# A change to a kernel

A Trainium2 kernel in raw Bass. Each change is traced through the code before it is run; then its result is given, and at the end why.

## The inputs

The reference program's inputs, by name, type and shape:

~~~text
x: float32 [8, 256, 128]
itok_B_0_7: int32 [8]
itok_B_0_3: int32 [8]
L0_cond_wi: float32 [512, 128]
L0_cond_wo: float32 [128, 512]
L0_cond_common_wi_a: float32 [16, 128]
L0_cond_common_wi_b: float32 [512, 16]
L0_cond_common_wo_a: float32 [16, 512]
L0_cond_common_wo_b: float32 [128, 16]
L0_cond_experts_wi_a: float32 [8, 16, 128]
L0_cond_experts_wi_b: float32 [8, 512, 16]
L0_cond_experts_wo_a: float32 [8, 16, 512]
L0_cond_experts_wo_b: float32 [8, 128, 16]
L0_ffn_Wg: float32 [4, 128, 4]
L0_ffn_bg: float32 [4, 4]
L0_ffn_W1: float32 [4, 128, 512]
L0_ffn_b1: float32 [4, 512]
L0_ffn_W2: float32 [4, 512, 128]
L0_ffn_b2: float32 [4, 128]
L1_cond_lora_A: float32 [4, 16, 128]
L1_cond_lora_B: float32 [4, 128, 16]
L1_cond_lang_embed: float32 [4, 128]
L1_ffn_w1_w: float32 [512, 128]
L1_ffn_w1_s: float32 [512]
L1_ffn_w2_w: float32 [512, 128]
L1_ffn_w2_s: float32 [512]
L1_ffn_h1_w: float32 [512, 512]
L1_ffn_h1_s: float32 [512]
L1_ffn_h2_w: float32 [512, 512]
L1_ffn_h2_s: float32 [512]
L1_ffn_w3_w: float32 [128, 512]
L1_ffn_w3_s: float32 [128]
~~~

## The kernel

This version passes the check below. Parts that the changes do not touch are left out, as marked.

~~~python
from contextlib import ExitStack
import concourse.bass as bass
from concourse import mybir
ACT = mybir.ActivationFunctionType
ALU = mybir.AluOpType
AX_X = mybir.AxisListType.X
F32 = mybir.dt.float32
F32R = mybir.dt.float32r
I32 = mybir.dt.int32
P = 128
BATCHES, SEQ, D = 8, 256, 128
TOKENS = BATCHES * SEQ
CHUNK = 512
CHUNKS = TOKENS // CHUNK
PER_CHUNK = CHUNK // SEQ
F = 512
FC = F // P
RANK = 16
LORA_EXPERTS, LANGS = 8, 4
# ... lines 20 to 26 stand in the diff
MOE_AT = {0: [0], 1: [1], 2: [2], 3: [3], 4: [4], 5: [5], 6: [6, 7]}
FFN_PIECES = 3 + 2 * FC
WARM = 11
RING = 6
MOE_PIECES = 2 * EXPERTS * F // F
V_B1, V_B2, V_S1, V_S2, V_H1, V_H2, V_S3, V_WG = 0, 16, 20, 24, 28, 32, 36, 37
V_N = V_WG + ROUNDS * EXPERTS
MERGES = 2 * BATCHES + 2
Y_COND = BATCHES
Y_MOE = Y_COND + ROUNDS * STEPS
ADD0 = 2
# ... lines 38 to 44 stand in the diff
             + [(H1, 0, 0), (PROJECT, CHUNKS - 1, 0), (H1, 0, 1), (GATED, CHUNKS - 1, 0), (GATED, CHUNKS - 1, 1),
                (H1, 0, 2), (GATED, CHUNKS - 1, 2), (GATED, CHUNKS - 1, 3), (H1, 0, 3)]
# ... lines 47 to 53 left out
SLOTS = 5
# ... lines 55 to 58 left out
def adaln_ffn(nc, x_t, batch_ids, cond_base, lora_all, lang_lora, lang_embed,
              moe_w, vecs, gate_bias, ffn_w, out_t):
    ctx = ExitStack()
    with ctx:
        def sb(name, shape, dt):
            return ctx.enter_context(nc.sbuf_tensor(name, shape, dt))
        def sem(name):
            return ctx.enter_context(nc.semaphore(name))
        x0 = sb("x0", [P, CHUNKS, CHUNK], F32)
        cur = sb("cur", [P, CHUNKS, CHUNK], F32)
        xhi = sb("xhi", [P, CHUNKS, CHUNK], F32R)
        xlo = sb("xlo", [P, CHUNKS, CHUNK], F32R)
        moe_hi = sb("moe_hi", [P, 2, EXPERTS * F], F32R)
        moe_lo = sb("moe_lo", [P, 2, EXPERTS * F], F32R)
        ffn_hi = sb("ffn_hi", [P, FFN_PIECES, F], F32R)
# ... lines 74 to 81 stand in the diff
        stage = sb("stage", [P, RING * F], F32)
        vec = sb("vec", [P, V_N], F32)
        low_max = sb("low_max", [P, FFN_PIECES], F32)
# ... lines 85 to 110 stand in the diff
        lang_f = [at.rearrange("p h (b n) -> p (h b) n", n=2 * D) for at in (act_out[:, 0, :, :], prod[:])]
        merged = act_out[:, 1, :, :]
        mer_hi = ffn_hi[:, 0:2 * AHEAD, :].rearrange("p (b m) f -> p b m f", m=2)
        mer_lo = ffn_lo[:, 0:2 * AHEAD, :].rearrange("p (b m) f -> p b m f", m=2)
        moe_raw = cw_all[:].rearrange("p s e t -> p s (e t)")
        silu = stage[:, 0:FC * CHUNK].rearrange("p (f t) -> p f t", t=CHUNK)
        ffn_raw = stage[:].rearrange("p (i f) -> p i f", f=F)
        bank = ctx.enter_context(nc.psum_tensor("bank", [P, 8, CHUNK], F32))
        MERGE, GATE, LAST = 6, 7, 3
        x_in = [sem(f"x_in{c}") for c in range(CHUNKS)]
        ids_in, base_in, lang_in, small_in = (sem(n) for n in ("ids_in", "base_in", "lang_in", "small_in"))
        lora_in = [sem(f"lora_in{b}") for b in range(BATCHES)]
        moe_in = [sem(f"moe_in{i}") for i in range(4)]
        ffn_in = [sem(f"ffn_in{i}") for i in range(2)]
        const_done = sem("const_done")
# ... lines 126 to 132 left out
        cond_cur, cond_xhi = sem("cond_cur"), sem("cond_xhi")
        h_done = sem("h_done")
        g_done = sem("g_done")
        hi_done, lo_done = sem("hi_done"), sem("lo_done")
        y_done = sem("y_done")
        prod_done = sem("prod_done")
        add_done = sem("add_done")
# ... lines 140 to 148 stand in the diff
        proj_done, z_hi = sem("proj_done"), sem("z_hi")
        evac_done = sem("evac_done")
        gated_done, silu_done = sem("gated_done"), sem("silu_done")
        unit_done = sem("unit_done")
        o_done, gelu_done = sem("o_done"), sem("gelu_done")
        low_done = [sem(f"low_done{i}") for i in range(2)]
        out_done = sem("out_done")
# ... lines 156 to 160 left out
        def project_bank(c):
            return LAST if c == CHUNKS - 1 else GATE
        def gated_bank(c, f):
            return (0, 2, 6, 4)[f] if c < CHUNKS - 1 else FC + 2 * (f % 2)
        def out_bank(c):
# ... lines 166 to 175 stand in the diff
        def _(sp):
            sp.dma_start(ids[:], batch_ids).then_inc(ids_in, 16)
            sp.dma_start(x0[:, 0, :], x_t[:, 0:CHUNK]).then_inc(x_in[0], 16)
            sp.dma_start(base, cond_base).then_inc(base_in, 16)
            sp.wait_ge(ids_in, 16)
            for b in range(BATCHES):
                e = sp.value_load(ids[0:1, b:b + 1], min_val=0, max_val=LORA_EXPERTS - 1)
                sp.dma_start(lora[lora_rows(b), b // 4, :],
                             lora_all[bass.ds(e, 1), :, :].rearrange("e r n -> (e r) n")).then_inc(lora_in[b], 16)
                if b % 2 == 1 and b // 2 + 1 < CHUNKS:
# ... lines 186 to 203 stand in the diff
                sp.dma_start(cw_all[:, slot, :, :].rearrange("p e t -> p (e t)"),
                             cw_dram[slot:slot + 1, :].to_broadcast([P, EXPERTS * CHUNK])).then_inc(cw_ready[slot], 16)
            for slot in range(2):
                store_gate(slot, slot + 1, None, 16 * slot + 16)
            sp.wait_ge(moe_lo_done, MOE_PIECES)
            for slot in range(2):
                broadcast_gate(slot)
            with sp.Fori(1, ROUNDS * CHUNKS // 2) as pair:
# ... lines 212 to 219 stand in the diff
                sp.wait_ge(evac_done, Z_ALL + c + 1)
                sp.dma_start(out_t[:, c * CHUNK:(c + 1) * CHUNK], x0[:, c, :]).then_inc(out_done, 16)
# ... lines 222 to 234 stand in the diff
                for m in range(2 * b + 5 if b >= 0 else 0, min(2 * b + 7, 2 * BATCHES)):
                    pool.wait_ge(mer_hi_done, m + 1)
                    pool.tensor_tensor(mer_lo[:, m // 2 % AHEAD, m % 2, :], merged[:, m % 2, :],
                                       mer_hi[:, m // 2 % AHEAD, m % 2, :].bitcast(F32), ALU.subtract)\
                        .then_inc(mer_lo_done, 1)
                for i in MOE_AT.get(b, ()):
                    piece = slice((i % EXPERTS) * F, (i % EXPERTS + 1) * F)
                    pool.wait_ge(moe_hi_done, i + 1)
# ... lines 243 to 272 stand in the diff
            def product(out, w_hi, w_lo, r_hi, r_lo, start, stop):
                pe.matmul(out, w_hi, r_hi, start=start, stop=False)
                mm = pe.matmul(out, w_hi, r_lo, start=False, stop=stop and w_lo is None)
# ... lines 276 to 302 left out
            def cond_hidden(b):
# ... lines 304 to 308 left out
                for f in range(FC):
                    w = slice(f * P, (f + 1) * P)
                    mm = product(bank[:, 2 * (b % 2) + f // 2, (f % 2) * SEQ:(f % 2 + 1) * SEQ],
# ... lines 312 to 314 left out
            def cond_out(b):
# ... lines 316 to 318 left out
                if c >= 2 and b % PER_CHUNK == 0:
                    pe.wait_ge(xs_done, c - 1)
                for fc in range(FC):
                    w = slice(fc * D, (fc + 1) * D)
                    r = slice((fc % 2) * SEQ, (fc % 2 + 1) * SEQ)
# ... lines 324 to 340 stand in the diff
                    pe.wait_ge(xs_done, CHUNKS * rnd + c + 1)
# ... lines 342 to 347 left out
            def expert_out(n, s):
                e = s % EXPERTS
                pe.wait_ge(add_done, n + 1)
                for fc in range(FC):
# ... lines 352 to 354 left out
                    mm = product(bank[:, 4 + s % 2, :], moe_hi[:, 1, w], moe_lo[:, 1, w],
                                 hid_hi[:, s % 2, fc, :], hid_lo[:, s % 2, fc, :], fc == 0, fc == FC - 1)
                mm.then_inc(y_done, 1)
# ... lines 358 to 364 stand in the diff
                else:
                    pe.wait_ge(unit_done, FC * (c - 1) + LAST // 2 + 1)
                for j in range(PER_CHUNK):
                    b, t = PER_CHUNK * c + j, slice(j * SEQ, (j + 1) * SEQ)
                    mm = product(bank[:, project_bank(c), t], lang_hi[:, b, :], lang_lo[:, b, :], xhi[:, c, t], xlo[:, c, t],
                                 True, True)
                mm.then_inc(proj_done, 1)
            def round_steps(rnd, last):
                for s in range(STEPS):
                    n = STEPS * rnd + s
                    if s < STEPS - 1:
                        expert_in(n + 1, s + 1, rnd)
                    elif not last:
                        expert_in(n + 1, 0, rnd + 1)
# ... lines 379 to 407 stand in the diff
            merge(EARLY - 1)
            for b in range(BATCHES):
# ... lines 410 to 417 stand in the diff
                if b % 2 == 0 and c >= 0:
# ... lines 419 to 433 stand in the diff
            def gated(c, f, w_lo):
                at = gated_bank(c, f)
                if c == 0:
                    if f == 0:
                        pe.wait_ge(evac_done, Z_ALL - 2)
                    if f < 2:
                        pe.wait_ge(g_done, FC * (ROUNDS * STEPS - 1) + 2 * f + 2)
# ... lines 441 to 452 left out
            def contract(out, piece, w, t, w_lo):
                for i in range(FC):
                    if i % 2 == 0:
# ... lines 456 to 462 stand in the diff
                at = wide_at(kind, c)
                if at == 0:
# ... lines 465 to 473 left out
                first = 2 + FC * (kind - H1)
# ... lines 475 to 497 left out
        def _(act):
            def merged_high(m):
# ... lines 500 to 509 left out
                act.activation(mer_hi[:, b % AHEAD, m % 2, :], merged[:, m % 2, :], ACT.Copy).then_inc(mer_hi_done, 1)
# ... lines 511 to 522 stand in the diff
                    if f % 2 == 0 and not first:
                        act.wait_ge(lo_done, 2 * n + f // 2 - 1)
                    act.wait_ge(h_done, FC * n + f + 1)
                    act.activation(act_out[:, f // 2, f % 2, :], bank[:, f, :], ACT.Gelu_apprx_tanh,
                                   bias=vec[:, V_B1 + e * FC + f:V_B1 + e * FC + f + 1]).then_inc(g_done, 1)
# ... lines 528 to 533 left out
            def project_high(c):
                act.wait_ge(proj_done, c + 1)
                for j in range(PER_CHUNK):
                    b, t = PER_CHUNK * c + j, slice(j * SEQ, (j + 1) * SEQ)
                    act.activation(xhi[:, c, t], bank[:, project_bank(c), t], ACT.Identity, bias=emb[:, b:b + 1])\
                       .then_inc(z_hi, 1)
# ... lines 540 to 560 stand in the diff
                        act.activation(ffn_hi[:, s, :], ffn_raw[:, s % RING, :], ACT.Copy).then_inc(ffn_hi_done, 1)
# ... lines 562 to 567 left out
            def conditioned(c):
                act.wait_ge(y_done, PER_CHUNK * (c + 1))
                if c >= CHUNKS - 2:
# ... lines 571 to 578 stand in the diff
                half = slice((i % 2) * 2 * F, (i % 2 + 1) * 2 * F)
                act.dma_start(moe_raw[:, i // 2, half], moe_w[:, i // 2, half]).then_inc(moe_in[i], 16)
            relu_high(0)
            for b in range(BATCHES):
# ... lines 583 to 587 left out
                if b % 2 == 0 and c + 2 < CHUNKS:
                    act.wait_ge(x_in[c + 2], 16)
# ... lines 590 to 597 stand in the diff
                    piece = slice((i % EXPERTS) * F, (i % EXPERTS + 1) * F)
# ... lines 599 to 609 stand in the diff
            def high(t, pr, done, count):
# ... lines 611 to 617 stand in the diff
                if kind == PROJECT:
                    project_high(c)
                    high(hidden_at(GATED, c - 1), 1, unit_done, FC * c)
                elif kind == GATED:
# ... lines 622 to 624 left out
                    for f in range(FC):
# ... lines 626 to 628 left out
                        act.activation(silu[:, f, :], bank[:, gated_bank(c, f), :], ACT.Silu,
                                       scale=vec[:, V_S1 + f:V_S1 + f + 1]).then_inc(silu_done, 1)
# ... lines 631 to 647 left out
        def _(dve):
# ... lines 649 to 652 left out
            def merged_sum(m):
# ... lines 654 to 665 left out
                if m >= 2:
# ... lines 667 to 720 stand in the diff
                dve.wait_ge(y_done, Y_COND + n + 1)
# ... lines 722 to 739 stand in the diff
                        hidden_low(n + 1, 0)
                    if last and e == 1 and c >= 1:
# ... lines 742 to 752 stand in the diff
                                          apply_absolute_value=True).then_inc(low_max_done, 1)
                    elif last and s == FFN_PIECES + 1:
                        dve.wait_ge(low_max_done, FFN_PIECES)
                        dve.tensor_reduce(low_row[:], low_max[:], AX_X, ALU.max).then_inc(low_max_done, 1)
# ... lines 757 to 764 left out
            def project_low(c):
                dve.wait_ge(z_hi, PER_CHUNK * c + PER_CHUNK)
                for j in range(PER_CHUNK):
                    b, t = PER_CHUNK * c + j, slice(j * SEQ, (j + 1) * SEQ)
                    dve.scalar_tensor_tensor(xlo[:, c, t], bank[:, project_bank(c), t], emb[:, b:b + 1],
                                             xhi[:, c, t].bitcast(F32), ALU.add, ALU.subtract).then_inc(evac_done, 1)
            def conditioned_low(c):
                dve.wait_ge(cond_cur, c + 1)
                dve.wait_ge(cond_xhi, c + 1)
# ... lines 774 to 785 stand in the diff
                                         hid_hi[:, b % 2, 0:2, :].bitcast(F32), ALU.max, ALU.subtract)\
                   .then_inc(relu_lo, 1)
            dve.wait_ge(x_in[0], 16)
            dve.tensor_copy(xhi[:, 0, :], x0[:, 0, :]).then_inc(x0_hi, 1)
# ... lines 790 to 793 left out
            for b in range(BATCHES):
# ... lines 795 to 797 left out
                if b % 2 == 0 and c >= 0:
                    if c == 0:
                        split_gate()
# ... lines 801 to 828 stand in the diff
                    project_low(c)
                    stage_low(hidden_at(GATED, c - 1), 1)
                elif kind == W3:
                    dve.wait_ge(y_done, Y_MOE + c + 1)
                    dve.scalar_tensor_tensor(x0[:, c, :], bank[:, out_bank(c), :], vec[:, V_S3:V_S3 + 1], cur[:, c, :],
                                             ALU.mult, ALU.add).then_inc(evac_done, 1)
                else:
                    t = hidden_at(kind, c)
                    if kind == GATED:
                        for f in range(FC):
# ... lines 839 to 843 left out
                            dve.scalar_tensor_tensor(unsplit(t)[:, f, :], bank[:, gated_bank(c, f) + 1, :],
# ... lines 845 to 851 stand in the diff
                            stage_low(t, 1)
                    else:
                        for pr in range(2):
                            stage_low(t, pr)
# ... lines 856 to 893 left out
~~~

## The check

Each version is built for the chip and then run in the instruction-level simulator with its race detector on. The run must end, and the outputs must be finite and agree with the reference within bounds. A version can fail by a data race, a semaphore race, a deadlock, NaN or inf, wrong values, a read of memory that it has not written, or a refusal by the build. The simulator fills memory that was never written with NaN and refuses most reads of bytes that still belong to an earlier tile.

## Change 1, to the kernel above

~~~diff
--- before.py
+++ after.py
@@ -20,7 +20,8 @@
 COND_ALPHA = 2.0
 EXPERTS, ROUNDS = 4, 4
 STEPS = CHUNKS * EXPERTS
-BLOCKS = CHUNK // P
+SQ = 32
+BLOCKS = CHUNK // SQ
 EARLY = 6
 AHEAD = 4
 LORA_W = D + F + F + D
@@ -38,7 +39,9 @@
 ADD_MOE = ADD0 + ROUNDS * STEPS
 LO_MOE = 2 * ROUNDS * STEPS
 Z_ALL = 2 * CHUNKS
-GATE_OPS = 12
+GATE_OPS = 14
+CONSTS = 5 + EXPERTS
+GATE_HALF = 8
 GATED, H1, H2, W3, PROJECT, MIXTURE = range(6)
 FFN_UNITS = ([(GATED, 0, 0), (GATED, 0, 1), (MIXTURE, CHUNKS - 1, 0), (GATED, 0, 2), (GATED, 0, 3)]
              + [(GATED, c, f) for c in range(1, CHUNKS - 1) for f in range(FC)]
@@ -74,8 +77,8 @@
         ffn_lo = sb("ffn_lo", [P, FFN_PIECES, F], F32R)
         lang_hi = sb("lang_hi", [P, BATCHES, D], F32R)
         lang_lo = sb("lang_lo", [P, BATCHES, D], F32R)
-        hid_hi = sb("hid_hi", [P, 3, FC, CHUNK], F32R)
-        hid_lo = sb("hid_lo", [P, 3, FC, CHUNK], F32R)
+        hid_hi = sb("hid_hi", [P, 2, FC, CHUNK], F32R)
+        hid_lo = sb("hid_lo", [P, 2, FC, CHUNK], F32R)
         act_out = sb("act_out", [P, 2, 2, CHUNK], F32)
         cw_all = sb("cw_all", [P, 2, EXPERTS, CHUNK], F32)
         prod = sb("prod", [P, 2, CHUNK], F32)
@@ -85,26 +88,31 @@
         low_row = sb("low_row", [P, 1], F32)
         low_any = sb("low_any", [P, 1], F32)
         emb = sb("emb", [P, BATCHES], F32)
-        wg = sb("wg", [P, ROUNDS * 2 * EXPERTS], F32R)
-        gbias = sb("gbias", [P, ROUNDS * EXPERTS], F32)
+        gbias = sb("gbias", [SQ, ROUNDS * EXPERTS], F32)
+        wg_raw = sb("wg_raw", [P, ROUNDS, SQ], F32)
+        wg = sb("wg", [P, ROUNDS, SQ], F32R)
+        wg_now = sb("wg_now", [P, SQ], F32R)
         ids = sb("ids", [1, 2 * BATCHES], I32)
-        ident = sb("ident", [P, P], F32)
-        upper = sb("upper", [P, EXPERTS, EXPERTS], F32)
-        need = sb("need", [P, EXPERTS], F32)
-        logit = sb("logit", [P, BLOCKS, EXPERTS], F32)
-        beats = sb("beats", [P, BLOCKS, EXPERTS, EXPERTS], F32)
-        beats_up = sb("beats_up", [P, BLOCKS, EXPERTS, EXPERTS], F32)
-        net = sb("net", [P, BLOCKS, EXPERTS, EXPERTS], F32)
-        wins = sb("wins", [P, BLOCKS, EXPERTS], F32)
-        chosen = sb("chosen", [P, BLOCKS, EXPERTS], F32)
-        top = sb("top", [P, BLOCKS], F32)
-        below = sb("below", [P, BLOCKS, EXPERTS], F32)
-        below_ch = sb("below_ch", [P, BLOCKS, EXPERTS], F32)
-        second = sb("second", [P, BLOCKS], F32)
-        half_gap = sb("half_gap", [P, BLOCKS, EXPERTS], F32)
-        tanh_gap = sb("tanh_gap", [P, BLOCKS, EXPERTS], F32)
-        cw_tok = sb("cw_tok", [P, EXPERTS, BLOCKS], F32)
-        cw_row = sb("cw_row", [EXPERTS * BLOCKS, P], F32)
+        blank = sb("blank", [P, P], F32)
+        upper = sb("upper", [SQ, EXPERTS, EXPERTS], F32)
+        need = sb("need", [SQ, EXPERTS], F32)
+        turned = sb("turned", [SQ, BLOCKS, SQ], F32)
+        logit_lo = sb("logit_lo", [SQ, BLOCKS, EXPERTS], F32)
+        logit = sb("logit", [SQ, BLOCKS, EXPERTS], F32)
+        beats = sb("beats", [SQ, BLOCKS, EXPERTS, EXPERTS], F32)
+        beats_up = sb("beats_up", [SQ, BLOCKS, EXPERTS, EXPERTS], F32)
+        net = sb("net", [SQ, BLOCKS, EXPERTS, EXPERTS], F32)
+        wins = sb("wins", [SQ, BLOCKS, EXPERTS], F32)
+        chosen = sb("chosen", [SQ, BLOCKS, EXPERTS], F32)
+        half_chosen = sb("half_chosen", [SQ, BLOCKS, EXPERTS], F32)
+        top = sb("top", [SQ, BLOCKS], F32)
+        below = sb("below", [SQ, BLOCKS, EXPERTS], F32)
+        below_ch = sb("below_ch", [SQ, BLOCKS, EXPERTS], F32)
+        second = sb("second", [SQ, BLOCKS], F32)
+        half_gap = sb("half_gap", [SQ, BLOCKS, EXPERTS], F32)
+        tanh_gap = sb("tanh_gap", [SQ, BLOCKS, EXPERTS], F32)
+        cw_tok = sb("cw_tok", [SQ, BLOCKS, SQ], F32)
+        cw_row = sb("cw_row", [SQ, CHUNK], F32)
         cw_dram = nc.dram_tensor("cw_dram", [2, EXPERTS * CHUNK], F32).ap()
         base = cur[:, CHUNKS - 2:CHUNKS, :]
         lora = stage[:, 0:2 * LORA_W].rearrange("p (h n) -> p h n", h=2)
@@ -140,9 +148,8 @@
         res_done = sem("res_done")
         xhi_done, xs_done = sem("xhi_done"), sem("xs_done")
         logit_done, gate_step, tanh_done = sem("logit_done"), sem("gate_step"), sem("tanh_done")
-        wg_hi, wg_done = sem("wg_hi"), sem("wg_done")
-        cw_done, cw_turned, cw_copied, cw_stored = (
-            sem(n) for n in ("cw_done", "cw_turned", "cw_copied", "cw_stored"))
+        wg_step, wg_done = sem("wg_step"), sem("wg_done")
+        cw_done, cw_turned, cw_stored = (sem(n) for n in ("cw_done", "cw_turned", "cw_stored"))
         cw_ready = [sem(f"cw_ready{i}") for i in range(2)]
         ffn_hi_done, ffn_lo_done = sem("ffn_hi_done"), sem("ffn_lo_done")
         low_max_done, low_any_done = sem("low_max_done"), sem("low_any_done")
@@ -166,10 +173,14 @@
             return FC - 1 + FC * (c % 2)
         def unsplit(t):
             return cw_all[:, t % 2, :, :] if t < CHUNKS else act_out[:].rearrange("p a b t -> p (a b) t")
-        def l1_hidden(parts, mixture, t):
-            if t % SLOTS < 3:
-                return parts[:, t % SLOTS, :, :]
-            return mixture[:, t % SLOTS - 3, :].rearrange("p (i t) -> p i t", t=CHUNK)
+        def l1_hidden(hidden, mixture, x, t):
+            if t % SLOTS < 2:
+                return hidden[:, t % SLOTS, :, :]
+            return x if t % SLOTS == 4 else mixture[:, t % SLOTS - 2, :].rearrange("p (i t) -> p i t", t=CHUNK)
+        def l1_hi(t):
+            return l1_hidden(hid_hi, moe_hi, xhi, t)
+        def l1_lo(t):
+            return l1_hidden(hid_lo, moe_lo, xlo, t)
         def batch_cols(b):
             return slice(SEQ * (b % PER_CHUNK), SEQ * (b % PER_CHUNK) + SEQ)
         @block.sync
@@ -186,18 +197,19 @@
                     c = b // 2 + 1
                     sp.dma_start(x0[:, c, :], x_t[:, c * CHUNK:(c + 1) * CHUNK]).then_inc(x_in[c], 16)
             sp.dma_start(vec[:], vecs).then_inc(small_in, 16)
-            sp.dma_start(gbias[:], gate_bias.to_broadcast([P, ROUNDS * EXPERTS])).then_inc(small_in, 16)
+            sp.dma_start(gbias[:], gate_bias.to_broadcast([SQ, ROUNDS * EXPERTS])).then_inc(small_in, 16)
             for b in range(BATCHES):
                 e = sp.value_load(ids[0:1, BATCHES + b:BATCHES + b + 1], min_val=0, max_val=LANGS - 1)
                 sp.dma_start(lang_f[b // 4][0:RANK, b % 4, :],
                              lang_lora[bass.ds(e, 1), :, :].rearrange("e r n -> (e r) n")).then_inc(lang_in, 16)
                 sp.dma_start(emb[:, b:b + 1],
                              lang_embed[bass.ds(e, 1), :].rearrange("e d -> d e")).then_inc(lang_in, 16)
-            def store_gate(slot, copied, read, stored):
-                sp.wait_ge(cw_copied, copied)
+            def store_gate(slot, turned, read, stored):
+                sp.wait_ge(cw_turned, turned)
                 if read is not None:
                     sp.wait_ge(cw_ready[slot], read)
-                sp.dma_start(cw_dram[slot:slot + 1, :].rearrange("s (r t) -> (s r) t", t=P), cw_row[:])\
+                sp.dma_start(cw_dram[slot:slot + 1, :].rearrange("s (e t) -> (s e) t", t=CHUNK),
+                             cw_row[0:EXPERTS, :])\
                   .then_inc(cw_stored, 16)
                 sp.wait_ge(cw_stored, stored)
             def broadcast_gate(slot):
@@ -212,8 +224,8 @@
                 read = sp.to_reg(16 * pair)
                 counts = [(sp.to_reg(2 * pair + slot + 1), sp.to_reg(32 * pair + 16 * slot + 16),
                            sp.to_reg(2 * EXPERTS * pair + EXPERTS * (slot - 1) + ADD0)) for slot in range(2)]
-                for slot, (copied, stored, gated) in enumerate(counts):
-                    store_gate(slot, copied, read, stored)
+                for slot, (turned, stored, gated) in enumerate(counts):
+                    store_gate(slot, turned, read, stored)
                     sp.wait_ge(add_done, gated)
                     broadcast_gate(slot)
             for c in range(CHUNKS):
@@ -222,13 +234,13 @@
             sp.wait_ge(out_done, 16 * CHUNKS)
         @block.gpsimd
         def _(pool):
-            pool.memset(ident[:], 0.0).then_inc(const_done, 1)
+            pool.memset(blank[:], 0.0).then_inc(const_done, 1)
+            pool.memset(wg_raw[:], 0.0).then_inc(const_done, 1)
+            pool.memset(cw_tok[:], 0.0).then_inc(const_done, 1)
             pool.memset(upper[:], 1.0).then_inc(const_done, 1)
             for i in range(EXPERTS):
                 pool.memset(need[:, i:i + 1], 2.0 - i).then_inc(const_done, 1)
-            pool.wait_ge(const_done, 2 + EXPERTS)
-            pool.affine_select(out=ident[:], in_=ident[:], compare_op=ALU.not_equal, fill=1.0, base=0,
-                               pattern=[[-1, P]], channel_multiplier=1).then_inc(const_done, 1)
+            pool.wait_ge(const_done, 4)
             pool.affine_select(out=upper[:], in_=upper[:], compare_op=ALU.is_gt, fill=0.0, base=0,
                                pattern=[[-1, EXPERTS], [1, EXPERTS]], channel_multiplier=0).then_inc(const_done, 1)
             for b in range(-1, BATCHES):
@@ -243,30 +255,41 @@
                     pool.tensor_tensor(moe_lo[:, i // EXPERTS, piece], moe_raw[:, i // EXPERTS, piece],
                                        moe_hi[:, i // EXPERTS, piece].bitcast(F32), ALU.subtract)\
                         .then_inc(moe_lo_done, 1)
-            def residual(c):
-                pool.wait_ge(logit_done, CHUNKS * (ROUNDS - 1) + c + 1)
-                pool.wait_ge(xs_done, CHUNKS * (ROUNDS - 1) + c + 1)
-                pool.tensor_tensor(cur[:, c, :], cur[:, c, :], x0[:, c, :], ALU.add).then_inc(res_done, 1)
+            def mixture_add(rnd, s, last):
+                n, c, e = STEPS * rnd + s, s // EXPERTS, s % EXPERTS
+                if e == EXPERTS - 1:
+                    return
+                pool.wait_ge(prod_done, n + 1)
+                pool.wait_ge(add_done, ADD0 + n)
+                if last and e == 0:
+                    pool.tensor_tensor(cur[:, c, :], cur[:, c, :], x0[:, c, :], ALU.add).then_inc(res_done, 1)
+                    pool.wait_ge(res_done, c + 1)
+                pool.tensor_tensor(cur[:, c, :], cur[:, c, :], prod[:, s % 2, :], ALU.add).then_inc(add_done, 1)
             pool.wait_ge(merge_done, MERGES)
             pool.dma_start(ffn_raw, ffn_w[:, 0:RING, :]).then_inc(ffn_in[0], 16)
-            for c in range(CHUNKS - 1):
-                residual(c)
-            for i in range(FFN_PIECES):
-                if i == 2:
-                    residual(CHUNKS - 1)
-                if i == FFN_PIECES - RING:
-                    pool.wait_ge(ffn_lo_done, i)
-                    pool.dma_start(ffn_raw[:, 0:i, :], ffn_w[:, RING:FFN_PIECES, :]).then_inc(ffn_in[1], 16)
-                pool.wait_ge(ffn_hi_done, i + 1)
-                pool.tensor_tensor(ffn_lo[:, i, :], ffn_raw[:, i % RING, :], ffn_hi[:, i, :].bitcast(F32),
+            pool.wait_ge(xs_done, CHUNKS)
+            for i in range(2):
+                pool.memset(prod[:, i, :], 0.0).then_inc(add_done, 1)
+            with pool.Fori(0, ROUNDS - 1) as rnd:
+                for s in range(STEPS):
+                    mixture_add(rnd, s, False)
+            for s in range(STEPS):
+                mixture_add(ROUNDS - 1, s, True)
+                if s >= FFN_PIECES:
+                    continue
+                if s == FFN_PIECES - RING:
+                    pool.wait_ge(ffn_lo_done, s)
+                    pool.dma_start(ffn_raw[:, 0:s, :], ffn_w[:, RING:FFN_PIECES, :]).then_inc(ffn_in[1], 16)
+                pool.wait_ge(ffn_hi_done, s + 1)
+                pool.tensor_tensor(ffn_lo[:, s, :], ffn_raw[:, s % RING, :], ffn_hi[:, s, :].bitcast(F32),
                                    ALU.subtract).then_inc(ffn_lo_done, 1)
             pool.wait_ge(low_max_done, FFN_PIECES + 1)
             pool.partition_all_reduce(low_any[:], low_row[:], P, bass.bass_isa.ReduceOp.max).then_inc(low_any_done, 1)
             for c in range(CHUNKS):
                 t = hidden_at(GATED, c)
                 pool.wait_ge(hi_done, LO_MOE + 2 * t + 1)
-                pool.tensor_tensor(l1_hidden(hid_lo, moe_lo, t)[:, 0:2, :], unsplit(t)[:, 0:2, :],
-                                   l1_hidden(hid_hi, moe_hi, t)[:, 0:2, :].bitcast(F32), ALU.subtract)\
+                pool.tensor_tensor(l1_lo(t)[:, 0:2, :], unsplit(t)[:, 0:2, :],
+                                   l1_hi(t)[:, 0:2, :].bitcast(F32), ALU.subtract)\
                     .then_inc(low_done[0], 1)
         @block.tensor
         def _(pe):
@@ -324,17 +347,9 @@
                     mm = product(bank[:, 4 + c % 2, batch_cols(b)], mer_hi[:, b % AHEAD, 1, w], mer_lo[:, b % AHEAD, 1, w],
                                  hid_hi[:, b % 2, fc // 2, r], hid_lo[:, b % 2, fc // 2, r], fc == 0, fc == FC - 1)
                 mm.then_inc(y_done, 1)
-            def logits(c, rnd):
-                for t in range(BLOCKS):
-                    out = bank[:, GATE, 2 * t * EXPERTS:2 * (t + 1) * EXPERTS]
-                    both = wg[:, bass.ds(2 * EXPERTS * rnd, 2 * EXPERTS)]
-                    pe.matmul(out, xhi[:, c, t * P:(t + 1) * P], both, start=True, stop=False)
-                    mm = pe.matmul(out, xlo[:, c, t * P:(t + 1) * P], both, start=False, stop=True)
-                mm.then_inc(logit_done, 1)
-            def turn_gate(q):
-                pe.wait_ge(cw_done, q + 1)
-                pe.transpose(bank[0:EXPERTS * BLOCKS, GATE, P:2 * P], cw_tok[:].rearrange("p e t -> p (e t)"),
-                             ident[:]).then_inc(cw_turned, 1)
+            def logits(c):
+                pe.matmul(bank[0:SQ, GATE, :], wg_now[:], xhi[:, c, :], start=True, stop=False)
+                pe.matmul(bank[0:SQ, GATE, :], wg_now[:], xlo[:, c, :], start=False, stop=True).then_inc(logit_done, 1)
             def expert_in(n, s, rnd):
                 c, e = s // EXPERTS, s % EXPERTS
                 if e == 0:
@@ -358,7 +373,7 @@
             def project(c):
                 pe.wait_ge(xs_done, CHUNKS * ROUNDS + c + 1)
                 if c == 0:
-                    pe.wait_ge(cw_copied, CHUNKS * ROUNDS)
+                    pe.wait_ge(gate_step, GATE_OPS * (CHUNKS * ROUNDS - 1) + 1)
                     pe.wait_ge(merge_free, MERGES)
                 elif c < CHUNKS - 1:
                     pe.wait_ge(evac_done, 2 * c)
@@ -379,29 +394,27 @@
                     c = s // EXPERTS - 1
                     if s == 1:
                         pe.wait_ge(xs_done, CHUNKS * rnd + CHUNKS)
-                        pe.wait_ge(cw_copied, CHUNKS * rnd + CHUNKS - 1)
-                        logits(CHUNKS - 1, rnd)
+                        pe.wait_ge(gate_step, GATE_OPS * (CHUNKS * rnd + CHUNKS - 2) + 1)
+                        logits(CHUNKS - 1)
                     elif s % EXPERTS == 1:
                         if last:
                             project(c)
                         else:
+                            if c == 0:
+                                pe.wait_ge(wg_done, rnd + 2)
                             pe.wait_ge(xs_done, CHUNKS * (rnd + 1) + c + 1)
-                            pe.wait_ge(cw_copied, CHUNKS * (rnd + 1) + c)
-                            logits(c, rnd + 1)
+                            pe.wait_ge(gate_step, GATE_OPS * (CHUNKS * (rnd + 1) + c - 1) + 1)
+                            logits(c)
                     if last and s == STEPS - 1:
                         return
                     if last and s == STEPS - 2:
                         pe.wait_ge(low_any_done, 1)
                         pe.reg_load(inexact, low_any[0:1, 0:1].bitcast(I32))
                     expert_out(n, s)
-                    if s == 3:
-                        turn_gate(CHUNKS * rnd + CHUNKS - 1)
-                    elif s % EXPERTS == 3 and not last:
-                        turn_gate(CHUNKS * (rnd + 1) + c)
             inexact = pe.alloc_register("inexact")
-            pe.wait_ge(const_done, 4 + EXPERTS)
+            pe.wait_ge(const_done, 1)
             for i in range(WARM):
-                pe.matmul(bank[:, GATE, 0:P], ident[:], ident[:], start=True, stop=True)
+                pe.matmul(bank[:, GATE, 0:P], blank[:], blank[:], start=True, stop=True)
             for m in range(EARLY - 1):
                 merge(m)
             cond_hidden(0)
@@ -410,8 +423,6 @@
                 c = b // 2 - 1
                 if b + 1 < BATCHES:
                     cond_hidden(b + 1)
-                if b % 2 == 0 and c >= 1:
-                    turn_gate(c - 1)
                 if 2 * b + 6 < MERGES:
                     merge(2 * b + 6)
                 cond_out(b)
@@ -419,15 +430,14 @@
                     if c == 0:
                         pe.wait_ge(wg_done, 1)
                     else:
-                        pe.wait_ge(cw_copied, c)
+                        pe.wait_ge(gate_step, GATE_OPS * (c - 1) + 1)
                     pe.wait_ge(xs_done, c + 1)
-                    logits(c, 0)
+                    logits(c)
                 if 2 * b + 7 < MERGES:
                     merge(2 * b + 7)
             pe.wait_ge(moe_lo_done, MOE_PIECES)
             pe.wait_ge(relu_lo, BATCHES)
             expert_in(0, 0, 0)
-            turn_gate(CHUNKS - 2)
             with pe.Fori(0, ROUNDS - 1) as rnd:
                 round_steps(rnd, False)
             round_steps(ROUNDS - 1, True)
@@ -456,7 +466,7 @@
                         pe.wait_ge(low_done[i // 2], t + 1)
                     at, cols = piece(i, w)
                     mm = product(out, ffn_hi[:, at, cols], w_lo and ffn_lo[:, at, cols],
-                                 l1_hidden(hid_hi, moe_hi, t)[:, i, :], l1_hidden(hid_lo, moe_lo, t)[:, i, :],
+                                 l1_hi(t)[:, i, :], l1_lo(t)[:, i, :],
                                  i == 0, i == FC - 1)
                 return mm
             def wide(kind, c, o, w_lo):
@@ -511,12 +521,6 @@
             def tanh_gate(q):
                 act.wait_ge(gate_step, GATE_OPS * q + GATE_OPS)
                 act.activation(tanh_gap[:], half_gap[:], ACT.Tanh).then_inc(tanh_done, 1)
-            def copy_gate(q, first):
-                act.wait_ge(cw_turned, q + 1)
-                if not first:
-                    act.wait_ge(cw_stored, 16 * q)
-                act.activation(cw_row[:], bank[0:EXPERTS * BLOCKS, GATE, P:2 * P], ACT.Copy, scale=0.5)\
-                   .then_inc(cw_copied, 1)
             def hidden(n, s, first=False):
                 e = s % EXPERTS
                 for f in range(FC):
@@ -540,21 +544,16 @@
             def round_steps(rnd, last):
                 for s in range(STEPS):
                     n = STEPS * rnd + s
-                    if s <= EXPERTS:
-                        if s % EXPERTS == 0:
-                            copy_gate(CHUNKS * rnd + CHUNKS - 2 + s // EXPERTS, False)
-                    elif s % EXPERTS == 0 and not last:
-                        copy_gate(CHUNKS * (rnd + 1) + s // EXPERTS - 2, False)
                     if s < STEPS - 1:
                         hidden(n + 1, s + 1)
                     elif not last:
                         hidden(n + 1, 0)
                     c = s // EXPERTS - 1
-                    if s == 2:
+                    if s == 3:
                         tanh_gate(CHUNKS * rnd + CHUNKS - 1)
                     elif s % EXPERTS == 1 and s > 1 and last:
                         project_high(c)
-                    elif s % EXPERTS == 2 and not last:
+                    elif s % EXPERTS == 3 and not last:
                         tanh_gate(CHUNKS * (rnd + 1) + c)
                     if last and s < FFN_PIECES:
                         act.wait_ge(ffn_in[s // RING], 16)
@@ -571,8 +570,8 @@
                     act.wait_ge(merge_free, 2 * BATCHES)
                 act.activation(cur[:, c, :], bank[:, 4 + c % 2, :], ACT.Copy).then_inc(cond_cur, 1)
                 act.activation(xhi[:, c, :], bank[:, 4 + c % 2, :], ACT.Copy).then_inc(cond_xhi, 1)
-            act.wait_ge(const_done, 2 + EXPERTS)
-            act.activation(low_any[0:1, :], need[0:1, 0:1], ACT.Gelu_apprx_tanh)
+            act.wait_ge(const_done, 1)
+            act.activation(low_any[0:1, :], blank[0:1, 0:1], ACT.Gelu_apprx_tanh)
             for m in range(EARLY - 1):
                 merged_high(m)
             for i in range(4):
@@ -590,8 +589,6 @@
                     act.activation(xhi[:, c + 2, :], x0[:, c + 2, :], ACT.Copy).then_inc(x0_hi, 1)
                 if b + 1 < BATCHES:
                     relu_high(b + 1)
-                if b % 2 == 0 and c >= 1:
-                    copy_gate(c - 1, c == 1)
                 if 2 * b + 6 < MERGES:
                     merged_high(2 * b + 6)
                 for i in MOE_AT.get(b, ()):
@@ -599,11 +596,12 @@
                     act.wait_ge(moe_in[i // 2], 16)
                     act.activation(moe_hi[:, i // EXPERTS, piece], moe_raw[:, i // EXPERTS, piece], ACT.Copy)\
                        .then_inc(moe_hi_done, 1)
-                if b % 2 == 1 and b >= 3:
-                    tanh_gate(c)
+                if b % 2 == 0 and c >= 1:
+                    tanh_gate(c - 1)
             conditioned(CHUNKS - 1)
             act.wait_ge(mer_lo_done, 2 * BATCHES)
             hidden(0, 0, True)
+            tanh_gate(CHUNKS - 2)
             with act.Fori(0, ROUNDS - 1) as rnd:
                 round_steps(rnd, False)
             round_steps(ROUNDS - 1, True)
@@ -611,7 +609,7 @@
                 if pr == 0 and t < 2:
                     act.wait_ge(y_done, Y_MOE - 1 + t)
                 act.wait_ge(done, count)
-                act.activation(l1_hidden(hid_hi, moe_hi, t)[:, 2 * pr:2 * pr + 2, :], unsplit(t)[:, 2 * pr:2 * pr + 2, :],
+                act.activation(l1_hi(t)[:, 2 * pr:2 * pr + 2, :], unsplit(t)[:, 2 * pr:2 * pr + 2, :],
                                ACT.Copy)\
                    .then_inc(hi_done, 1)
             for kind, c in FFN_STAGES:
@@ -667,54 +665,63 @@
                     dve.wait_ge(mer_lo_done, m - 1)
                 dve.scalar_tensor_tensor(merged[:, m % 2, :], bank[:, merge_bank(m), :], COND_ALPHA, base[:, m % 2, :],
                                          ALU.mult, ALU.add).then_inc(merge_free, 1)
-            def gate_scores(c, rnd):
+            def gate_order(c, rnd):
                 q = CHUNKS * rnd + c
                 at = GATE_OPS * q
-                shape = [P, BLOCKS, EXPERTS, EXPERTS]
+                shape = [SQ, BLOCKS, EXPERTS, EXPERTS]
                 dve.wait_ge(logit_done, q + 1)
-                parts = bank[:, GATE, 0:2 * BLOCKS * EXPERTS].rearrange("p (t h e) -> p t h e", h=2, e=EXPERTS)
-                dve.tensor_tensor(logit[:], parts[:, :, 1, :], gbias[:, bass.ds(EXPERTS * rnd, EXPERTS)].unsqueeze(1)
-                                  .to_broadcast([P, BLOCKS, EXPERTS]), ALU.add).then_inc(gate_step, 1)
+                dve.transpose(turned[:].rearrange("p t r -> p (t r)"), bank[0:SQ, GATE, :]).then_inc(gate_step, 1)
                 dve.wait_ge(gate_step, at + 1)
-                dve.tensor_tensor(logit[:], parts[:, :, 0, :], logit[:], ALU.add).then_inc(gate_step, 1)
+                dve.tensor_tensor(logit_lo[:], turned[:, :, EXPERTS:2 * EXPERTS],
+                                  gbias[:, bass.ds(EXPERTS * rnd, EXPERTS)].unsqueeze(1)
+                                  .to_broadcast([SQ, BLOCKS, EXPERTS]), ALU.add).then_inc(gate_step, 1)
                 dve.wait_ge(gate_step, at + 2)
+                dve.tensor_tensor(logit[:], turned[:, :, 0:EXPERTS], logit_lo[:], ALU.add).then_inc(gate_step, 1)
+                dve.wait_ge(gate_step, at + 3)
                 dve.tensor_tensor(beats[:], logit[:].unsqueeze(3).to_broadcast(shape),
                                   logit[:].unsqueeze(2).to_broadcast(shape), ALU.is_ge).then_inc(gate_step, 1)
                 dve.tensor_reduce(top[:], logit[:], AX_X, ALU.max).then_inc(gate_step, 1)
-                dve.wait_ge(gate_step, at + 3)
+                dve.wait_ge(gate_step, at + 4)
                 dve.tensor_tensor(beats_up[:].rearrange("p t i j -> p t (i j)"),
                                   beats[:].rearrange("p t i j -> p t (i j)"),
                                   upper[:].rearrange("p i j -> p (i j)").unsqueeze(1)
-                                  .to_broadcast([P, BLOCKS, EXPERTS * EXPERTS]), ALU.mult).then_inc(gate_step, 1)
-                dve.wait_ge(gate_step, at + 4)
-                dve.tensor_tensor(below[:], logit[:], top[:].unsqueeze(2).to_broadcast([P, BLOCKS, EXPERTS]),
+                                  .to_broadcast([SQ, BLOCKS, EXPERTS * EXPERTS]), ALU.mult).then_inc(gate_step, 1)
+                dve.wait_ge(gate_step, at + 5)
+                dve.tensor_tensor(below[:], logit[:], top[:].unsqueeze(2).to_broadcast([SQ, BLOCKS, EXPERTS]),
                                   ALU.subtract).then_inc(gate_step, 1)
-                dve.wait_ge(gate_step, at + 5)
+                dve.wait_ge(gate_step, at + 6)
                 dve.tensor_tensor(net[:], beats_up[:], beats_up[:].rearrange("p t i j -> p t j i"),
                                   ALU.subtract).then_inc(gate_step, 1)
-                dve.wait_ge(gate_step, at + 7)
+            def gate_choice(q):
+                at = GATE_OPS * q + GATE_HALF
+                dve.wait_ge(gate_step, at)
                 dve.tensor_reduce(wins[:], net[:], AX_X, ALU.add).then_inc(gate_step, 1)
-                dve.wait_ge(gate_step, at + 8)
-                dve.tensor_tensor(chosen[:], wins[:], need[:].unsqueeze(1).to_broadcast([P, BLOCKS, EXPERTS]),
+                dve.wait_ge(gate_step, at + 1)
+                dve.tensor_tensor(chosen[:], wins[:], need[:].unsqueeze(1).to_broadcast([SQ, BLOCKS, EXPERTS]),
                                   ALU.is_ge).then_inc(gate_step, 1)
-                dve.wait_ge(gate_step, at + 9)
+                dve.wait_ge(gate_step, at + 2)
                 dve.tensor_tensor(below_ch[:], below[:], chosen[:], ALU.mult).then_inc(gate_step, 1)
-                dve.wait_ge(gate_step, at + 10)
+                dve.tensor_scalar(half_chosen[:], chosen[:], 0.5, None, ALU.mult).then_inc(gate_step, 1)
+                dve.wait_ge(gate_step, at + 3)
                 dve.tensor_reduce(second[:], below_ch[:], AX_X, ALU.add).then_inc(gate_step, 1)
-                dve.wait_ge(gate_step, at + 11)
-                dve.scalar_tensor_tensor(half_gap[:], second[:].unsqueeze(2).to_broadcast([P, BLOCKS, EXPERTS]),
+                dve.wait_ge(gate_step, at + 5)
+                dve.scalar_tensor_tensor(half_gap[:], second[:].unsqueeze(2).to_broadcast([SQ, BLOCKS, EXPERTS]),
                                          -0.5, below[:], ALU.mult, ALU.add).then_inc(gate_step, 1)
-            def gate_weights(q):
+            def gate_weights(q, first=False):
                 dve.wait_ge(tanh_done, q + 1)
-                dve.scalar_tensor_tensor(cw_tok[:].rearrange("p e t -> p t e"), tanh_gap[:], 1.0, chosen[:],
+                dve.scalar_tensor_tensor(cw_tok[:, :, 0:EXPERTS], tanh_gap[:], 1.0, half_chosen[:],
                                          ALU.add, ALU.mult).then_inc(cw_done, 1)
+                dve.wait_ge(cw_done, q + 1)
+                if not first:
+                    dve.wait_ge(cw_stored, 16 * q)
+                dve.transpose(cw_row[:], cw_tok[:].rearrange("p t r -> p (t r)")).then_inc(cw_turned, 1)
             def hidden_low(n, s):
                 for pr in range(2):
                     dve.wait_ge(hi_done, 2 * n + pr + 1)
                     dve.tensor_tensor(hid_lo[:, s % 2, 2 * pr:2 * pr + 2, :], act_out[:, pr, :, :],
                                       hid_hi[:, s % 2, 2 * pr:2 * pr + 2, :].bitcast(F32), ALU.subtract)\
                        .then_inc(lo_done, 1)
-            def mixture_sum(rnd, s, last):
+            def mixture_sum(rnd, s):
                 n, c, e = STEPS * rnd + s, s // EXPERTS, s % EXPERTS
                 if e == 0:
                     dve.wait_ge(cw_ready[c % 2], 16 * (2 * rnd + c // 2 + 1))
@@ -722,18 +729,18 @@
                 dve.wait_ge(add_done, n + 1)
                 dve.scalar_tensor_tensor(prod[:, s % 2, :], bank[:, 4 + s % 2, :], vec[:, V_B2 + e:V_B2 + e + 1],
                                          cw_all[:, c % 2, e, :], ALU.add, ALU.mult).then_inc(prod_done, 1)
-                dve.wait_ge(prod_done, n + 1)
-                dve.wait_ge(add_done, ADD0 + n)
-                if last and e == 0:
-                    dve.wait_ge(res_done, c + 1)
-                dve.tensor_tensor(cur[:, c, :], cur[:, c, :], prod[:, s % 2, :], ALU.add).then_inc(add_done, 1)
+                if e == EXPERTS - 1:
+                    dve.wait_ge(prod_done, n + 1)
+                    dve.wait_ge(add_done, ADD0 + n)
+                    dve.tensor_tensor(cur[:, c, :], cur[:, c, :], prod[:, s % 2, :], ALU.add).then_inc(add_done, 1)
             def round_steps(rnd, last):
                 for s in range(STEPS):
                     n, c, e = STEPS * rnd + s, s // EXPERTS, s % EXPERTS
-                    if s == 3:
-                        gate_weights(CHUNKS * rnd + CHUNKS - 1)
-                    elif s % EXPERTS == 3 and not last:
-                        gate_weights(CHUNKS * (rnd + 1) + c - 1)
+                    if s <= EXPERTS:
+                        if e == 0:
+                            gate_weights(CHUNKS * rnd + CHUNKS - 2 + c)
+                    elif e == 0 and not last:
+                        gate_weights(CHUNKS * (rnd + 1) + c - 2)
                     if s < STEPS - 1:
                         hidden_low(n + 1, s + 1)
                     elif not last:
@@ -742,11 +749,18 @@
                         project_low(c - 1)
                     if last and s == STEPS - 1:
                         return
-                    mixture_sum(rnd, s, last)
+                    mixture_sum(rnd, s)
                     if s == 1:
-                        gate_scores(CHUNKS - 1, rnd)
-                    elif s % EXPERTS == 1 and not last:
-                        gate_scores(c - 1, rnd + 1)
+                        gate_order(CHUNKS - 1, rnd)
+                    elif s == 2:
+                        gate_choice(CHUNKS * rnd + CHUNKS - 1)
+                        if not last:
+                            dve.tensor_copy(wg_now[:], wg[:, bass.ds(rnd + 1, 1), :].rearrange("p r e -> p (r e)"))\
+                               .then_inc(wg_done, 1)
+                    elif e == 1 and not last:
+                        gate_order(c - 1, rnd + 1)
+                    elif e == 2 and not last:
+                        gate_choice(CHUNKS * (rnd + 1) + c - 1)
                     if last and 1 <= s <= FFN_PIECES:
                         dve.wait_ge(ffn_lo_done, s)
                         dve.tensor_reduce(low_max[:, s - 1:s], ffn_lo[:, s - 1, :].bitcast(F32), AX_X, ALU.max,
@@ -774,12 +788,17 @@
                 dve.tensor_tensor(xlo[:, c, :], bank[:, 4 + c % 2, :], xhi[:, c, :].bitcast(F32), ALU.subtract)\
                    .then_inc(xs_done, 1)
             def split_gate():
+                dve.wait_ge(const_done, 2)
                 dve.wait_ge(small_in, 32)
-                raw = vec[:, V_WG:V_N].rearrange("p (r e) -> p r e", e=EXPERTS)
-                parts = wg[:].rearrange("p (r h e) -> p r h e", h=2, e=EXPERTS)
-                dve.tensor_copy(parts[:, :, 0, :], raw).then_inc(wg_hi, 1)
-                dve.wait_ge(wg_hi, 1)
-                dve.tensor_tensor(parts[:, :, 1, :], raw, parts[:, :, 0, :].bitcast(F32), ALU.subtract).then_inc(wg_done, 1)
+                dve.tensor_copy(wg_raw[:, :, 0:EXPERTS], vec[:, V_WG:V_N].rearrange("p (r e) -> p r e", e=EXPERTS))\
+                   .then_inc(wg_step, 1)
+                dve.wait_ge(wg_step, 1)
+                dve.tensor_copy(wg[:], wg_raw[:]).then_inc(wg_step, 1)
+                dve.wait_ge(wg_step, 2)
+                dve.tensor_tensor(wg[:, :, EXPERTS:2 * EXPERTS], wg_raw[:, :, 0:EXPERTS],
+                                  wg[:, :, 0:EXPERTS].bitcast(F32), ALU.subtract).then_inc(wg_step, 1)
+                dve.wait_ge(wg_step, 3)
+                dve.tensor_copy(wg_now[:], wg[:, 0, :]).then_inc(wg_done, 1)
             def relu_low(b):
                 dve.wait_ge(relu_hi, b + 1)
                 dve.scalar_tensor_tensor(hid_lo[:, b % 2, 0:2, :], bank[:, 2 * (b % 2):2 * (b % 2) + 2, :], 0.0,
@@ -801,28 +820,28 @@
                     conditioned_low(c)
                 elif c >= 0:
                     if c == 0:
-                        dve.wait_ge(const_done, 4 + EXPERTS)
-                    gate_scores(c, 0)
+                        dve.wait_ge(const_done, CONSTS)
+                    gate_order(c, 0)
                 if 2 * b + 6 < MERGES:
                     merged_sum(2 * b + 6)
                 if b + 1 < BATCHES:
                     relu_low(b + 1)
-                if b % 2 == 1 and c >= 0:
-                    gate_weights(c)
+                if b % 2 == 0 and c >= 1:
+                    gate_choice(c - 1)
+                elif c >= 1:
+                    gate_weights(c - 1, c == 1)
                 if b % 2 == 0 and c + 2 < CHUNKS:
                     x0_low(c + 2)
             conditioned_low(CHUNKS - 1)
-            dve.wait_ge(xs_done, CHUNKS)
-            for i in range(2):
-                dve.memset(prod[:, i, :], 0.0).then_inc(add_done, 1)
+            gate_choice(CHUNKS - 2)
             hidden_low(0, 0)
             with dve.Fori(0, ROUNDS - 1) as rnd:
                 round_steps(rnd, False)
             round_steps(ROUNDS - 1, True)
             def stage_low(t, pr):
                 dve.wait_ge(hi_done, LO_MOE + 2 * t + pr + 1)
-                dve.tensor_tensor(l1_hidden(hid_lo, moe_lo, t)[:, 2 * pr:2 * pr + 2, :], unsplit(t)[:, 2 * pr:2 * pr + 2, :],
-                                  l1_hidden(hid_hi, moe_hi, t)[:, 2 * pr:2 * pr + 2, :].bitcast(F32), ALU.subtract)\
+                dve.tensor_tensor(l1_lo(t)[:, 2 * pr:2 * pr + 2, :], unsplit(t)[:, 2 * pr:2 * pr + 2, :],
+                                  l1_hi(t)[:, 2 * pr:2 * pr + 2, :].bitcast(F32), ALU.subtract)\
                    .then_inc(low_done[pr], 1)
             for kind, c in FFN_STAGES:
                 if kind == PROJECT:
@@ -845,7 +864,7 @@
                                                      vec[:, V_S2 + f:V_S2 + f + 1], silu[:, f, :],
                                                      ALU.mult, ALU.mult).then_inc(unit_done, 1)
                             if c == 0 and f == 1:
-                                mixture_sum(ROUNDS - 1, STEPS - 1, True)
+                                mixture_sum(ROUNDS - 1, STEPS - 1)
                             if c == 1 and f == 1:
                                 split_cur(ROUNDS - 1, CHUNKS - 1)
                         if c == CHUNKS - 1:
~~~

### Trace

1. Hunks in order.
- Constants: `SQ = 32`, BLOCKS 4 → 16, `GATE_OPS = 14`, `CONSTS`, `GATE_HALF = 8`.
- Buffers: `hid_hi`/`hid_lo` shrink to 2 slots. `wg_raw`, `wg`, `wg_now`, `blank`, `turned`, `cw_tok`, `cw_row` and the 32-partition gate tiles are new or reshaped.
- Semaphores: `wg_step` replaces `wg_hi`; `cw_copied` goes.
- `l1_hi`/`l1_lo`: the FFN hidden slots, now with `xhi`/`xlo` as the fifth.
- SP: `gbias` on 32 partitions; `store_gate` waits on `cw_turned`.
- Pool: new constants, the prod memsets, `mixture_add` over all rounds, and ffn_lo folded into the last round.
- PE: one-shot `logits`, `turn_gate` removed, `gate_step` waits on bank 7.
- ACT: `copy_gate` removed, `tanh_gate` moved.
- DVE: `gate_order`, `gate_choice`, transposes, and `mixture_sum` adding only for e == 3.

2. Constants. Pool issues blank 1, wg_raw 2, cw_tok 3, upper 4, need 5..8 and affine_select 9. `CONSTS` = 5 + 4 = 9. PE and ACT wait for 1 and touch only `blank`. `split_gate` waits for 2, which covers `wg_raw`. `need`, `upper` and `cw_tok` are first used by DVE after `dve.wait_ge(const_done, CONSTS)`. Counts agree.

3. gate_step counts. `gate_order` increments for turned 1, logit_lo 2, logit 3, beats 4, top 5, beats_up 6, below 7, net 8, equal to `GATE_HALF`. `gate_choice` adds wins 9, chosen 10, below_ch 11, half_chosen 12, second 13, half_gap 14. The waits at+1, +2, +3 and +5 (relative to 8) cover wins, chosen, below_ch and second. `tanh_gate(q)` waits 14q+14, the half_gap. These close.

4. Bank 7. Could `logits` overwrite scores still being read? The only reader is `dve.transpose(turned..., bank[0:SQ, GATE, :])`, which makes gate_step 14q+1. PE waits `GATE_OPS * (c - 1) + 1` before chunks 1 and 2 of the first round, `GATE_OPS * (CHUNKS * (rnd + 1) + c - 1) + 1` before chunks 0 to 2 of round rnd + 1, `14*(4rnd+2)+1` before chunk 3, and `14*15+1` before `project(0)`. The overwrite is ordered by those waits.

5. New operands. `logits` takes a [128,32] stationary operand, a 512-column moving operand and one bank as output: legal. The DVE transposes are [32,512] in 32×32 blocks, a size the Trainium skill's page on VectorE allows. The output rows are the gate columns, so `turned[:, t, e]` holds token t*32+p. `wg_now` is rewritten at s = 2 after `gate_order` has waited for logit_done of chunk 3, and PE waits `wg_done` rnd+2 before the next round's first logits. `wg_raw` columns 8..31 are zero from the memset.

6. Gate pipeline order. DVE b=3 does order(0), b=4 choice(0), b=5 order(1) then weights(0). ACT's `tanh_gate(0)` at b=4 needs only choice(0). Later, choice(2) comes before the rounds, weights(2) at s=0, order(3) at s=1, choice(3) at s=2, tanh at ACT s=3 and weights(3) at s=4. No chosen or half_chosen is overwritten before use. SP with pair=1: slot 0 gates its broadcast at add_done 8−4+2 = 6 and slot 1 at 10. DVE s=8 needs cw_stored 64, which precedes the broadcast gate of 10. No cycle here.

7. add_done with two incrementers. Pool's memsets give 1 and 2. For n = 0, 1, 2 Pool waits prod_done n+1 and add_done 2+n, then increments. For n = 3 Pool returns; DVE waits add_done 5 and makes it 6. Pool at n = 4 waits for 6. The increments form one chain, so no wait can be met by a different one. `prod[:, s % 2, :]` is reused after add_done n+1, meaning add n−2 is complete.

8. Pool's last round, early trips. rnd = 3, n = 48+s. s = 0 waits prod_done 49, does the residual add and the mixture add, then ffn_lo piece 0. DVE at s = 1 runs `mixture_sum` and then waits ffn_lo_done 1. At s = 5 the second DMA follows ffn_lo_done 5; ACT at s = 6 waits for it. At s = 10 the last piece is done. DVE at s = 12 reduces `low_max` and makes low_max_done 12. All this advances.

9. Pool's last round, end. After s = 11 (e = 3, return), s = 12 and s = 13 wait prod_done 61 and 62, then s = 14 executes `pool.wait_ge(prod_done, n + 1)` with n = 62, so 63; e = 2, so no early return. Only after the whole `for s in range(STEPS)` comes `pool.wait_ge(low_max_done, FFN_PIECES + 1)` and `partition_all_reduce(...).then_inc(low_any_done, 1)`. Who supplies prod_done 63?

10. Its source is DVE `mixture_sum(3, 14)`, the 63rd increment, since each call adds one. Before the product stands `dve.wait_ge(y_done, Y_COND + n + 1)` = 8+63 = 71. The first 8 increments are `cond_out`'s and the next 64 are one per `expert_out`, so 71 needs `expert_out(62, 14)`.

11. PE at last, s = 14: `if last and s == STEPS - 2: pe.wait_ge(low_any_done, 1)`, then `reg_load`, then `expert_out(n, s)`. Thus expert_out(62) stands behind low_any_done, which stands behind Pool's mixture_add for n = 62, behind prod_done 63, behind y_done 71, behind expert_out(62). Could another increment open it? low_any_done is incremented only by the all-reduce; FFN `y_done` increments come later on PE. Before the change Pool's path to the all-reduce needed ffn_lo and low_max but no prod_done, so the cycle is new. It is data-independent.

12. Remaining places. The FFN slots in `xhi`/`xlo` and the `low_done` path lie after this point. `split_cur` is partly left out; for c = 0 in the last round, the previous round's read of `cur` precedes the products that Pool waits for. The shapes checked give no build refusal.

13. Weighing: the earlier gate, logits and add chains close. The Pool–DVE–PE cycle at n = 62 is certain on every schedule and is reached before any output is stored. The forecast is a deadlock in the last round, with PE on low_any_done 1, Pool on prod_done 63 and DVE on y_done 71.

Verdict before the run: it deadlocks (chance of passing: 3 in 100).

### Result

The version deadlocked.

~~~text
DeadlockException: Deadlock detected!
simulate(): machine quiescent with 8 timeline(s) still parked — deadlock:
  Core 0: PE waits for PL, PL waits for DVE, DVE waits for PE.
  The program has branches, so an instruction said to be still to come may never run.
  Core 0: PE is stuck at I-2260 (TensorLoad, kernel.py:412): low_any_done (Sem159) is 0 and must be >= 1. PL I-593 (PartitionAllReduce, kernel.py:287) would add 1, but comes 3 instructions after I-590, where PL is stuck.
  Core 0: PL is stuck at I-590 (EventSemaphore, just before kernel.py:267): prod_done (Sem141) is 62 and must be >= 63. DVE I-5543 (TensorScalarPtr, kernel.py:730) would add 1, but comes 1 instruction after I-5542, where DVE is stuck; 1 more instruction would add to it.
  Core 0: DVE is stuck at I-5542 (EventSemaphore, just before kernel.py:730): y_done (Sem140) is 70 and must be >= 71. PE I-2275 (Matmult, kernel.py:301) would add 1, but comes 13 instructions after I-2260, where PE is stuck; 10 more instructions would add to it.
  Core 0: SP is stuck at I-374 (DMACopy, kernel.py:233): evac_done (Sem162) is 6 and must be >= 9. DVE I-5585 (TensorScalarPtr, kernel.py:783) would add 1, but comes 24 instructions after I-5542, where DVE is stuck; 5 more instructions would add to it.
  Core 0: ACT is stuck at I-4407 (Activation, kernel.py:627): gated_done (Sem163) is 0 and must be >= 1. PE I-2283 (Matmult, kernel.py:298) would add 1, but comes 19 instructions after I-2260, where PE is stuck; 31 more instructio
~~~

## Trying a fix

Steps 9 to 11 found it: PE holds at low_any_done 0 of 1, PL at prod_done 62 of 63, DVE at y_done 70 of 71; the text is cut inside ACT's. The all-reduce must precede Pool's n = 62 wait; moving it keeps PE's exactness test.

~~~diff
--- before.py
+++ after.py
@@ -275,4 +275,8 @@
                     mixture_add(rnd, s, False)
             for s in range(STEPS):
+                if s == STEPS - 2:
+                    pool.wait_ge(low_max_done, FFN_PIECES + 1)
+                    pool.partition_all_reduce(low_any[:], low_row[:], P, bass.bass_isa.ReduceOp.max)\
+                        .then_inc(low_any_done, 1)
                 mixture_add(ROUNDS - 1, s, True)
                 if s >= FFN_PIECES:
@@ -284,6 +288,4 @@
                 pool.tensor_tensor(ffn_lo[:, s, :], ffn_raw[:, s % RING, :], ffn_hi[:, s, :].bitcast(F32),
                                    ALU.subtract).then_inc(ffn_lo_done, 1)
-            pool.wait_ge(low_max_done, FFN_PIECES + 1)
-            pool.partition_all_reduce(low_any[:], low_row[:], P, bass.bass_isa.ReduceOp.max).then_inc(low_any_done, 1)
             for c in range(CHUNKS):
                 t = hidden_at(GATED, c)
~~~

DVE makes low_max_done 12 at s = 12, before product 62, and all eleven ffn_lo pieces are finished by then. Pool therefore reaches the all-reduce after n = 61 without needing expert_out(62). PE then supplies y_done 71, DVE prod_done 63 and Pool add_done 65 for the last mixture add. No count changes. The remaining risk is the FFN, which has not run with its fifth hidden slot in `xhi` and `xlo`; its printed order looks sound. Chance of passing: 80 in 100.

The patched version passed the check.

The run confirms that the deadlock is gone and that the rest, the FFN with its fifth hidden slot included, meets the check on this simulator; the patched version was not run on a chip. The patch cures the fault: the all-reduce still waits for `low_max_done` 12 and PE still waits for its result. It gives up no part of the change; Pool's add for n = 62 now stands behind the all-reduce.

## Why change 1 failed

The rule comes from the code: each engine's queue is in order, so an increment that another engine awaits must not stand behind a wait that needs that engine's later output. The kernel before the change kept the mixture adds on DVE, so Pool reached the all-reduce without a wait on `prod_done`.

A chip would hang too (not run): no wait depends on timing, and the Trainium skill's page on debugging hangs lists unsatisfiable semaphore waits as a cause.

The trace in hindsight. The forecast of the trace was right, by the real cause; steps 9 to 11 decided it and hold. Step 6 rested on a left-out assignment of `c` in the DVE loop, and step 12 on the partly left-out `split_cur`. The first run reached n = 62, so the gate, logits and add chains did not block before it; the patched version, with the same chains, settles them for the check, and the FFN after them.

To carry over. When work is moved onto an engine's queue ahead of an instruction that another engine awaits, list the waits the moved work brings, and check at the iteration where the other engine blocks that none of them needs that engine's later output.
